# A change to a kernel

A Trainium2 kernel in Tile for eight cores. Each change is traced through the code before it is run; then its result is given, and at the end why.

## The inputs

From the reference program:

~~~python
kernel_name = 'mk_flamingo_gated_d1_seqx_r4_4e4fe0'
~~~

The reference program's inputs, by name, type and shape, before any split over the cores:

~~~text
x: bfloat16 [2, 1024, 256]
ctx_768: bfloat16 [2, 64, 192]
g_xattn: bfloat16 [1]
g_ffn: bfloat16 [1]
L0_xattn_g_x: bfloat16 [256]
L0_xattn_b_x: bfloat16 [256]
L0_xattn_g_c: bfloat16 [192]
L0_xattn_b_c: bfloat16 [192]
L0_xattn_Wq: bfloat16 [256, 1024]
L0_xattn_Wk: bfloat16 [192, 1024]
L0_xattn_Wv: bfloat16 [192, 1024]
L0_xattn_Wo: bfloat16 [1024, 256]
L0_ffn_router_w: bfloat16 [256, 8]
L0_ffn_router_b: bfloat16 [8]
L0_ffn_w1: bfloat16 [8, 256, 512]
L0_ffn_b1: bfloat16 [8, 512]
L0_ffn_w2: bfloat16 [8, 512, 256]
L0_ffn_b2: bfloat16 [8, 256]
L0_ffn_sw1: bfloat16 [2, 256, 512]
L0_ffn_sb1: bfloat16 [2, 512]
L0_ffn_sw2: bfloat16 [2, 512, 256]
L0_ffn_sb2: bfloat16 [2, 256]
~~~

## The kernel

This version passes the check below.

~~~python
import contextlib
import concourse.tile as tile
import concourse.bass as bass
from concourse import mybir
from concourse.libnrt import PhysicalAddress, get_dma_mask_from_physical, logical_to_physical_core_id
BF = mybir.dt.bfloat16
F32 = mybir.dt.float32
A = mybir.AluOpType
AF = mybir.ActivationFunctionType
AX = mybir.AxisListType
EPS = 1e-5
def input_shard_spec():
    return {
        "x": ("core_a", ("core_b", "hbm"), None),
        "ctx_768": ("core_a", None, None),
    }
def kernel(tc, ins, outs):
    nc = tc.nc
    out = outs[0]
    x_d, ctx_d = ins["x"], ins["ctx_768"]
    I = lambda n: ins["L0_xattn_" + n]
    Fi = lambda n: ins["L0_ffn_" + n]
    mm = nc.tensor.matmul
    V, S, G, T = nc.vector, nc.scalar, nc.gpsimd, nc.tensor
    SY = nc.sync
    pid = nc.partition_id(engines=[mybir.EngineType.SP, mybir.EngineType.Activation])
    parts = [slice(0, 192), slice(192, 256)]
    with tc.sbuf_pool(name="sb", bufs=1) as sb:
        x_sb = sb.tile([128, 2, 256], BF, name="x_sb")
        SY.dma_start(out=x_sb[:], in_=x_d[0].rearrange("(p t) d -> p t d", t=2))
        c_sb = sb.tile([64, 192], BF, name="c_sb")
        S.dma_start(out=c_sb[:], in_=ctx_d[0])
        vx = sb.tile([128, 2, 2], F32, name="vx")
        vc = sb.tile([96, 2, 2], F32, name="vc")
        vcb = sb.tile([96, 2, 2], BF, name="vcb")
        for i in range(2):
            G.dma_start(out=vx[:, i, :], in_=I(("g_x", "b_x")[i])[:].rearrange("(p j) -> p j", j=2))
        wq = sb.tile([128, 2, 1024], BF, name="wq")
        SY.dma_start(out=wq[:], in_=I("Wq").rearrange("(p j) m -> p j m", j=2))
        for i in range(2):
            SY.dma_start(out=vcb[:, i, :], in_=I(("g_c", "b_c")[i])[:].rearrange("(p j) -> p j", j=2))
        wk = sb.tile([96, 2, 1024], BF, name="wk")
        SY.dma_start(out=wk[:], in_=I("Wk").rearrange("(p j) m -> p j m", j=2))
        tgr = sb.tile([128, 2], BF, name="tgr")
        SY.dma_start(out=tgr[:, 0:1], in_=ins["g_xattn"][:].unsqueeze(0).broadcast_to([128, 1]))
        SY.dma_start(out=tgr[:, 1:2], in_=ins["g_ffn"][:].unsqueeze(0).broadcast_to([128, 1]))
        wv = sb.tile([96, 2, 1024], BF, name="wv")
        SY.dma_start(out=wv[:], in_=I("Wv").rearrange("(p j) m -> p j m", j=2))
        wo = sb.tile([128, 8, 256], BF, name="wo")
        for hf in range(2):
            SY.dma_start(out=wo[64 * hf:64 * hf + 64],
                         in_=I("Wo")[512 * hf:512 * hf + 512].rearrange("(q p) d -> p q d", p=64))
        warm = sb.tile([128, 512], BF, name="warm")
        V.memset(warm[:], 0.0)
        epst = sb.tile([128, 2], F32, name="epst")
        V.memset(epst[:, 0:1], EPS * EPS)
        V.memset(epst[:, 1:2], EPS)
        idb = sb.tile([128, 128], BF, name="idb")
        V.memset(idb[:], 1.0)
        G.affine_select(out=idb[:], in_=idb[:], pattern=[[-1, 128]], compare_op=A.is_equal,
                        fill=0.0, base=0, channel_multiplier=1)
        mhalf = sb.tile([128, 2], F32, name="mhalf")
        G.memset(mhalf[:], -0.5)
        iota = sb.tile([128, 8], F32, name="iota")
        G.iota(iota[:], pattern=[[1, 8]], base=0, channel_multiplier=0, allow_small_or_imprecise_dtypes=True)
        blk = sb.tile([128, 128], BF, name="blk")
        V.memset(blk[:], 0.0)
        V.memset(blk[0:64, 0:64], 1.0)
        V.memset(blk[64:128, 64:128], 1.0)
        vB = sb.tile([128, 8, 128], BF, name="vB")
        V.memset(vB[:], 0.0)
        cT = sb.tile([128, 256], BF, name="cT")
        G.memset(cT[:], 1.0)
        land = [sb.tile([128, n, 256], BF, name=f"land{i}") for i, n in enumerate((7, 3, 4))]
        negm = sb.tile([128, 2, 2, 128], BF, name="negm")
        V.memset(negm[:], 0.0)
        sel0 = sb.tile([128, 8], BF, name="sel0")
        sel = sb.tile([128, 4, 2, 64], BF, name="sel")
        G.tensor_tensor(out=sel0[:], in0=idb[:, 0:8], in1=idb[:, 64:72], op=A.add)
        G.tensor_copy(out=sel[:], in_=sel0[:].rearrange("p (a b) -> p b a", a=2).unsqueeze(3).broadcast_to([128, 4, 2, 64]))
        for x in land:
            G.tensor_copy(out=x[:, 0, 0:1], in_=sel[:, 0, 0, 0:1])
        cbs = [sb.tile([128, 128], BF, name=f"cb{t}") for t in range(2)]
        for cb in cbs:
            V.memset(cb[:], 0.0)
        S.preload_act_table_set("natural_log_exp_and_others")
        rbb = sb.tile([128, 8], BF, name="rbb")
        SY.dma_start(out=rbb[:], in_=Fi("router_b")[:].unsqueeze(0).broadcast_to([128, 8]))
        rw = sb.tile([128, 2, 8], BF, name="rw")
        SY.dma_start(out=rw[:], in_=Fi("router_w").rearrange("(p j) e -> p j e", j=2))
        b1r = sb.tile([128, 512], BF, name="b1r")
        V.memset(b1r[:], 0.0)
        SY.dma_start(out=b1r[0:2, :], in_=Fi("sb1")[:])
        SY.dma_start(out=b1r[2:10, :], in_=Fi("b1")[:])
        w1s = sb.tile([128, 2, 2, 512], BF, name="w1s")
        SY.dma_start(out=w1s[:], in_=Fi("sw1").rearrange("e (p j) h -> p e j h", j=2))
        b2r = sb.tile([128, 256], BF, name="b2r")
        V.memset(b2r[:], 0.0)
        SY.dma_start(out=b2r[0:8, :], in_=Fi("b2")[:])
        SY.dma_start(out=b2r[8:10, :], in_=Fi("sb2")[:])
        w2s = sb.tile([128, 2, 4, 256], BF, name="w2s")
        SY.dma_start(out=w2s[:], in_=Fi("sw2").rearrange("e (k p) d -> p e k d", p=128))
        w1t, w2t = [], []
        for g in range(4):
            a = sb.tile([128, 2, 2, 512], BF, name=f"w1_{g}")
            b = sb.tile([128, 2, 4, 256], BF, name=f"w2_{g}")
            SY.dma_start(out=a[:], in_=Fi("w1")[2 * g:2 * g + 2].rearrange("e (p j) h -> p e j h", j=2))
            SY.dma_start(out=b[:], in_=Fi("w2")[2 * g:2 * g + 2].rearrange("e (k p) d -> p e k d", p=128))
            w1t.append(a)
            w2t.append(b)
        W1 = lambda e: w1s[:, e] if e < 2 else w1t[(e - 2) // 2][:, e % 2]
        W2 = lambda e: w2s[:, e] if e < 2 else w2t[(e - 2) // 2][:, e % 2]
        def stats(src, dst, nm):
            np_ = src.shape[0]
            st = sb.tile([np_, 6], F32, name=nm + "st")
            V.bn_stats(out=st[:], in_=src)
            V.bn_aggr(out=dst, in_=st[:])
        E = mybir.EngineType
        with tc.psum_pool(name="psA", bufs=1) as ps, contextlib.ExitStack() as order:
            def bank(nm, shape=(128, 512), dt=F32, tag="b", bufs=4):
                return ps.tile(list(shape), dt, name=nm, tag=tag, bufs=bufs)
            def small(nm, shape, dt):
                return ps.tile(list(shape), dt, name=nm, tag="tr", bufs=3)
            idle = [bank("idle", tag="f", bufs=1)]
            def fill(n, cols=128):
                for _ in range(n):
                    mm(idle[-1][:, 0:cols], lhsT=warm[:, 0:128], rhs=warm[:, 0:cols], start=True, stop=True)
            def rstd(mv, scale, eps):
                ln = sb.tile(list(mv.shape), F32, name="ln")
                S.activation(out=ln[:], in_=mv, func=AF.Ln, scale=scale, bias=eps)
                S.activation(out=mv, in_=ln[:], func=AF.Exp, scale=-0.5)
            order.enter_context(tc.manual_schedule(engines={E.PE, E.DVE, E.Activation}))
            fill(8, 512)
            mvx = sb.tile([128, 2, 2], F32, name="mvx")
            mvc = sb.tile([64, 2], F32, name="mvc")
            xn = sb.tile([128, 2, 256], BF, name="xn")
            xnT = sb.tile([128, 2, 256], BF, name="xnT")
            cn = sb.tile([64, 192], BF, name="cn")
            cnT = sb.tile([96, 2, 64], BF, name="cnT")
            stx = sb.tile([128, 2, 6], F32, name="stx")
            def norm_x(t):
                V.tensor_scalar(out=xn[:, t, :], in0=x_sb[:, t, :], scalar1=mvx[:, t, 0:1], scalar2=mvx[:, t, 1:2],
                                op0=A.subtract, op1=A.mult)
            def turn_x(t):
                px = [small("px", [128, 128], BF) for j in range(2)]
                for j in range(2):
                    T.transpose(out=px[j][:], in_=xn[:, t, j::2], identity=idb[:])
                V.tensor_scalar(out=xnT[:, 0, t * 128:(t + 1) * 128], in0=px[0][:],
                                scalar1=vx[:, 0, 0:1], scalar2=vx[:, 1, 0:1], op0=A.mult, op1=A.add)
                S.activation(out=xnT[:, 1, t * 128:(t + 1) * 128], in_=px[1][:], func=AF.Identity,
                             bias=vx[:, 1, 1:2], scale=vx[:, 0, 1:2])
            G.tensor_copy(out=vc[:], in_=vcb[:])
            V.bn_stats(out=stx[:, 0, :], in_=x_sb[:, 0, :])
            V.bn_aggr(out=mvx[:, 0, :], in_=stx[:, 0, :])
            rstd(mvx[:, 0, 1:2], 1.0 + EPS, epst[:, 0:1])
            stats(c_sb[:], mvc[:], "c")
            rstd(mvc[:, 1:2], 1.0, epst[0:64, 1:2])
            norm_x(0)
            V.bn_stats(out=stx[:, 1, :], in_=x_sb[:, 1, :])
            V.tensor_scalar(out=cn[:], in0=c_sb[:], scalar1=mvc[:, 0:1], scalar2=mvc[:, 1:2],
                            op0=A.subtract, op1=A.mult)
            turn_x(0)
            V.bn_aggr(out=mvx[:, 1, :], in_=stx[:, 1, :])
            rstd(mvx[:, 1, 1:2], 1.0 + EPS, epst[:, 0:1])
            qT = sb.tile([128, 8, 256], BF, name="qT")
            kT = sb.tile([128, 8, 64], BF, name="kT")
            def queries(t, half, evac):
                pq = bank("pq", (128, 4, 128))
                for i in range(4):
                    m = half * 4 + i
                    for j in range(2):
                        mm(pq[:, i, :], lhsT=wq[:, j, m * 128:(m + 1) * 128], rhs=xnT[:, j, t * 128:(t + 1) * 128],
                           start=(j == 0), stop=(j == 1))
                for i in range(0, 4, 4 // len(evac)):
                    n = 4 // len(evac)
                    m = half * 4 + i
                    evac[i // n](out=qT[:, m:m + n, t * 128:(t + 1) * 128], in_=pq[:, i:i + n, :])
            def keys(half, evac):
                pk = bank("pk", (128, 4, 64))
                for i in range(4):
                    m = half * 4 + i
                    for j in range(2):
                        mm(pk[:, i, :], lhsT=wk[:, j, m * 128:(m + 1) * 128], rhs=cnT[:, j, :],
                           start=(j == 0), stop=(j == 1))
                evac(out=kT[:, half * 4:half * 4 + 4, :], in_=pk[:])
            def values(hh, evac):
                pv = small("pv", [128, 512], F32)
                r = slice(64 * hh, 64 * hh + 64)
                for j in range(2):
                    mm(pv[r, :], lhsT=cnT[:, j, :], rhs=wv[:, j, hh * 512:(hh + 1) * 512], start=(j == 0),
                       stop=(j == 1), tile_position=(0, 64 * hh))
                return lambda: evac(out=vB[r, :, r], in_=pv[r, :].rearrange("p (a b) -> p a b", b=64))
            pc = small("pc", [96, 2, 64], BF)
            for j in range(2):
                T.transpose(out=pc[:, j, :], in_=cn[:, j::2], identity=idb[0:64, 0:64])
            for j in range(2):
                V.tensor_scalar(out=cnT[:, j, :], in0=pc[:, j, :], scalar1=vc[:, 0, j:j + 1],
                                scalar2=vc[:, 1, j:j + 1], op0=A.mult, op1=A.add)
            queries(0, 0, [S.copy])
            norm_x(1)
            queries(0, 1, [V.tensor_copy])
            keys(0, S.copy)
            keys(1, S.copy)
            turn_x(1)
            nmT = sb.tile([128, 2, 2, 128], BF, name="nmT")
            aT = sb.tile([128, 2, 2, 4, 128], BF, name="aT")
            oT = sb.tile([128, 2, 4, 256], BF, name="oT")
            oS = sb.tile([128, 2, 2, 4, 2, 64], BF, name="oS")
            psm, pT, pd, po, recs = {}, {}, {}, {}, {}
            def scores(t, parities):
                for s in parities:
                    psm[t, s] = bank("psm", (128, 8, 64))
                for p in range(8):
                    for s in parities:
                        r = slice(64 * s, 64 * s + 64)
                        mm(psm[t, s][:, p, :], lhsT=qT[r, p, t * 128:(t + 1) * 128], rhs=kT[r, p, :],
                           start=True, stop=True, tile_position=(64 * s, 0))
            def row_max(t, s):
                V.tensor_reduce(out=negm[:, t, s, 64 * s:64 * s + 8], in_=psm[t, s][:], axis=AX.X, op=A.max, negate=True)
            def turn_max(t, s, evac):
                pn = small("pn", [128, 128], BF)
                T.transpose(out=pn[:], in_=negm[:, t, s], identity=idb[:])
                evac(out=nmT[:, t, s, :], in_=pn[:])
            def scores_T(t, s):
                pT[t, s] = bank("pT", (128, 4, 128))
                r = slice(64 * s, 64 * s + 64)
                for m in range(4):
                    for hf in range(2):
                        mm(pT[t, s][64 * hf:64 * hf + 64, m, :], lhsT=kT[r, hf * 4 + m, :],
                           rhs=qT[r, hf * 4 + m, t * 128:(t + 1) * 128], start=(m == 0), stop=False,
                           tile_position=(64 * s, 64 * hf), skip_group_check=True)
            def probs(t, s):
                for m in range(4):
                    mm(pT[t, s][:, m, :], lhsT=sel[:, m].rearrange("p a b -> p (a b)"),
                       rhs=nmT[:, t, s, :], start=False, stop=(m == 3), skip_group_check=True)
            def exps(t, s):
                S.activation(out=aT[:, t, s], in_=pT[t, s][:], func=AF.Exp, scale=0.125)
            def weigh(t, s):
                pd[t, s] = small("pd", [128, 4, 2], F32)
                recs[t, s] = sb.tile([128, 4, 2], F32, name=f"rec{t}{s}")
                for m in range(4):
                    mm(pd[t, s][:, m, :], lhsT=aT[:, t, s, m, :], rhs=blk[:, ::64], start=True, stop=True)
                po[t, s] = small("po", [128, 4, 2, 64], F32) if (t, s) != (1, 1) else \
                    bank("po", [128, 4, 2, 64], tag="f", bufs=1)
                for m in range(4):
                    mm(po[t, s][:, m], lhsT=aT[:, t, s, m, :], rhs=vB[:, 2 * m + s, :], start=True, stop=True)
            def invert(t, s):
                V.reciprocal(out=recs[t, s][:], in_=pd[t, s][:])
            def normalize(t, s, m0=0, m1=4):
                V.tensor_tensor(out=oS[:, t, s, m0:m1], in0=po[t, s][:, m0:m1],
                                in1=recs[t, s][:, m0:m1].unsqueeze(3).broadcast_to([128, m1 - m0, 2, 64]), op=A.mult)
            def turn_rows(t, s, evac, m0=0, m1=4, cut=4):
                pt = small("pt", [128, m1 - m0, 128], BF)
                for m in range(m0, m1):
                    T.transpose(out=pt[:, m - m0, :], in_=oS[:, t, s, m].rearrange("p a b -> p (a b)"), identity=idb[:])
                for m in range(m0, m1, cut):
                    n = min(m + cut, m1)
                    evac(out=oT[:, s, m:n, t * 128:(t + 1) * 128], in_=pt[:, m - m0:n - m0])
            x2 = sb.tile([128, 2, 256], F32, name="x2")
            xfT = sb.tile([128, 2, 256], BF, name="xfT")
            mvf = sb.tile([128, 2, 2], F32, name="mvf")
            pw = {}
            def project(t, s, m0=0, m1=4):
                if s == 0 and m0 == 0:
                    pw[t] = bank("pw", (128, 256), tag="f", bufs=1) if t == 0 else small("pw", [128, 256], F32)
                for m in range(m0, m1):
                    mm(pw[t][:], lhsT=oT[:, s, m, t * 128:(t + 1) * 128], rhs=wo[:, 2 * m + s, :],
                       start=(s == 0 and m == 0), stop=(s == 1 and m == 3))
            def residual(t):
                V.scalar_tensor_tensor(out=x2[:, t, :], in0=pw[t][:], scalar=tg[:, 0:1], in1=x_sb[:, t, :],
                                       op0=A.mult, op1=A.add)
            def moments(t):
                stats(x2[:, t, :], mvf[:, t, :], f"f{t}")
                V.tensor_scalar(out=mvf[:, t, 1:2], in0=mvf[:, t, 1:2], scalar1=EPS, scalar2=None, op0=A.add)
                G.tensor_tensor(out=mvf[:, t, 1:2], in0=mvf[:, t, 1:2], in1=mhalf[:, 0:1], op=A.pow)
            xfs = {}
            def norm(t):
                xfs[t] = sb.tile([128, 256], BF, name=f"xf{t}")
                V.tensor_scalar(out=xfs[t][:], in0=x2[:, t, :], scalar1=mvf[:, t, 0:1], scalar2=mvf[:, t, 1:2],
                                op0=A.subtract, op1=A.mult)
            def turn_norm(t, evac):
                pf = small("pf", [128, 2, 128], BF)
                for j in range(2):
                    T.transpose(out=pf[:, j, :], in_=xfs[t][:, j::2], identity=idb[:])
                evac(out=xfT[:, :, t * 128:(t + 1) * 128], in_=pf[:])
            tg = sb.tile([128, 2], F32, name="tg")
            htg2 = sb.tile([128, 1], F32, name="htg2")
            gdum = sb.tile([128, 1], F32, name="gdum")
            b1T = sb.tile([128, 4, 10], F32, name="b1T")
            gate_steps = iter([
                lambda: V.tensor_scalar(out=tg[:], in0=tg[:], scalar1=1.0, scalar2=None, op0=A.add),
                lambda: V.reciprocal(out=tg[:], in_=tg[:]),
                lambda: V.tensor_scalar(out=tg[:], in0=tg[:], scalar1=-2.0, scalar2=1.0, op0=A.mult, op1=A.add),
                lambda: V.tensor_scalar(out=htg2[:], in0=tg[:, 1:2], scalar1=0.5, scalar2=None, op0=A.mult)])
            gate_step = lambda: next(gate_steps)()
            scores(0, (0, 1))
            row_max(0, 0)
            row_max(0, 1)
            values(0, S.copy)()
            take_v = values(1, S.copy)
            scores_T(0, 0)
            turn_max(0, 0, S.copy)
            take_v()
            V.tensor_scalar(out=tg[:], in0=tgr[:], scalar1=40.0, scalar2=None, op0=A.min)
            S.activation(out=tg[:], in_=tg[:], func=AF.Exp, scale=2.0)
            q10 = []
            queries(1, 0, [lambda **kw: q10.append(kw)])
            turn_max(0, 1, V.tensor_copy)
            V.tensor_copy(**q10[0])
            gate_step()
            probs(0, 0)
            exps(0, 0)
            scores_T(0, 1)
            probs(0, 1)
            exps(0, 1)
            gate_step()
            weigh(0, 0)
            invert(0, 0)
            queries(1, 1, [S.copy])
            weigh(0, 1)
            normalize(0, 0, 0, 2)
            normalize(0, 0, 2, 4)
            invert(0, 1)
            gate_step()
            gate_step()
            turn_rows(0, 0, S.copy, cut=2)
            normalize(0, 1, 0, 2)
            normalize(0, 1, 2, 4)
            scores(1, (0, 1))
            turn_rows(0, 1, S.copy, 0, 2)
            project(0, 0, 0, 2)
            turn_rows(0, 1, S.copy, 2, 4)
            row_max(1, 0)
            project(0, 0, 2, 4)
            row_max(1, 1)
            project(0, 1)
            residual(0)
            stats(x2[:, 0, :], mvf[:, 0, :], "f0")
            turn_max(1, 0, S.copy)
            scores_T(1, 0)
            turn_max(1, 1, S.copy)
            probs(1, 0)
            exps(1, 0)
            scores_T(1, 1)
            probs(1, 1)
            rstd(mvf[:, 0, 1:2], 1.0, epst[:, 1:2])
            exps(1, 1)
            S.activation(out=gdum[:], in_=aT[:, 1, 1, 3, 127:128], func=AF.Gelu)
            pbt = small("pbt", [128, 4, 128], BF)
            for k in range(4):
                T.transpose(out=pbt[:, k, :], in_=b1r[:, k * 128:(k + 1) * 128], identity=idb[:])
            norm(0)
            V.tensor_copy(out=b1T[:], in_=pbt[:, :, 0:10])
            idle.append(bank("idle2", tag="f", bufs=1))
            fill(4)
            turn_norm(0, V.tensor_copy)
            weigh(1, 0)
            invert(1, 0)
            acc = sb.tile([128, 2, 256], F32, name="acc")
            outb = sb.tile([128, 2, 256], BF, name="outb")
            comb = sb.tile([128, 2, 8], F32, name="comb")
            with tc.sbuf_pool(name="hb", bufs=6) as hb:
                hs = {}
                def gelu(e, h, ph, ks):
                    for i, k in enumerate(ks):
                        S.activation(out=h[:, k, :], in_=ph[:, i, :], func=AF.Gelu, bias=b1T[:, k, e:e + 1])
                def up(e, t=None):
                    n = 256 if t is None else 128
                    rhs = xfT[:] if t is None else xfT[:, :, t * 128:(t + 1) * 128]
                    hs[e, t] = h = hb.tile([128, 4, n], BF, name="h", tag="h")
                    per = 512 // n
                    for q in range(4 // per):
                        ph = bank("ph", (128, per, n))
                        for i in range(per):
                            k = q * per + i
                            for j in range(2):
                                mm(ph[:, i, :], lhsT=W1(e)[:, j, k * 128:(k + 1) * 128], rhs=rhs[:, j, :],
                                   start=(j == 0), stop=(j == 1))
                        gelu(e, h, ph, range(q * per, q * per + per))
                rt = {}
                def router(t):
                    pr = small("prt", [128, 8], F32)
                    for j in range(2):
                        mm(pr[:], lhsT=xfT[:, j, t * 128:(t + 1) * 128], rhs=rw[:, j, :], start=(j == 0), stop=(j == 1))
                    gt = sb.tile([128, 8], F32, name=f"gt{t}")
                    V.tensor_tensor(out=gt[:], in0=pr[:], in1=rbb[:], op=A.add)
                    mx = sb.tile([128, 8], F32, name=f"mx{t}")
                    V.max(out=mx[:], in_=gt[:])
                    ix = sb.tile([128, 8], mybir.dt.uint32, name=f"ix{t}")
                    V.max_index(out=ix[:], in_max=mx[:], in_values=gt[:])
                    ixf = sb.tile([128, 2], F32, name=f"ixf{t}")
                    V.tensor_copy(out=ixf[:], in_=ix[:, 0:2])
                    rt[t] = mx, ixf, sb.tile([128, 4], F32, name=f"pe{t}")
                    V.tensor_scalar(out=rt[t][2][:, 0:1], in0=mx[:, 0:1], scalar1=mx[:, 1:2], scalar2=None, op0=A.subtract)
                def squash(t):
                    pe = rt[t][2]
                    S.activation(out=pe[:, 1:2], in_=pe[:, 0:1], func=AF.Tanh, scale=0.5)
                def weights(t):
                    mx, ixf, pe = rt[t]
                    V.tensor_scalar(out=pe[:, 2:3], in0=pe[:, 1:2], scalar1=0.5, scalar2=0.5, op0=A.mult, op1=A.add)
                    V.tensor_scalar(out=pe[:, 3:4], in0=pe[:, 1:2], scalar1=-0.5, scalar2=0.5, op0=A.mult, op1=A.add)
                    o1 = sb.tile([128, 8], F32, name=f"o1{t}")
                    V.tensor_scalar(out=o1[:], in0=iota[:], scalar1=ixf[:, 0:1], scalar2=pe[:, 2:3], op0=A.is_equal, op1=A.mult)
                    o2 = sb.tile([128, 8], F32, name=f"o2{t}")
                    V.tensor_scalar(out=o2[:], in0=iota[:], scalar1=ixf[:, 1:2], scalar2=pe[:, 3:4], op0=A.is_equal, op1=A.mult)
                    V.tensor_tensor(out=o1[:], in0=o1[:], in1=o2[:], op=A.add)
                    V.tensor_scalar(out=comb[:, t, :], in0=o1[:], scalar1=tg[:, 1:2], scalar2=None, op0=A.mult)
                    cb = cbs[t]
                    V.tensor_scalar(out=cb[:, 0:8], in0=o1[:], scalar1=2.0, scalar2=None, op0=A.mult)
                def turn_comb(t):
                    pct = small("pct", [128, 128], BF)
                    T.transpose(out=pct[:], in_=cbs[t][:], identity=idb[:])
                    V.tensor_copy(out=cT[0:8, t * 128:(t + 1) * 128], in_=pct[0:8, :])
                ysh = bank("ysh", (128, 256), tag="f", bufs=1)
                def biases(y, t, cols, **kw):
                    mm(y, lhsT=cT[:, t * 128:(t + 1) * 128], rhs=b2r[:, cols], skip_group_check=True, **kw)
                def down(e, t):
                    y = ysh if e < 2 else small("y", [128, 256], F32)
                    for k in range(4):
                        mm(y[:], lhsT=hs[e, t][:, k, :], rhs=W2(e)[:, k, :],
                           start=(k == 0 and e != 1), stop=(k == 3 and e > 1), skip_group_check=True)
                    if e > 1:
                        V.scalar_tensor_tensor(out=(outb if (e, t) == (9, 0) else acc)[:, t, :], in0=y[:],
                                               scalar=comb[:, t, e - 2:e - 1],
                                               in1=(x2 if e == 2 else acc)[:, t, :], op0=A.mult, op1=A.add)
                def shared():
                    biases(ysh[:], 0, slice(0, 256), start=False, stop=True)
                    V.scalar_tensor_tensor(out=acc[:, 0, :], in0=ysh[:], scalar=htg2[:, 0:1], in1=acc[:, 0, :],
                                           op0=A.mult, op1=A.add)
                def shared_last():
                    for cols in parts:
                        y = small("y", [128, cols.stop - cols.start], F32)
                        biases(y[:], 1, cols, start=True, stop=False)
                        for e in range(2):
                            for k in range(4):
                                mm(y[:], lhsT=hs[e, 1][:, k, :], rhs=W2(e)[:, k, cols], start=False,
                                   stop=(e == 1 and k == 3), skip_group_check=True)
                        V.scalar_tensor_tensor(out=outb[:, 1, cols], in0=y[:], scalar=htg2[:, 0:1],
                                               in1=acc[:, 1, cols], op0=A.mult, op1=A.add)
                up(0, 0)
                weigh(1, 1)
                normalize(1, 0)
                invert(1, 1)
                normalize(1, 1)
                up(1, 0)
                turn_rows(1, 0, V.tensor_copy)
                up(2, 0)
                turn_rows(1, 1, V.tensor_copy)
                router(0)
                down(0, 0)
                project(1, 0)
                project(1, 1)
                squash(0)
                up(3, 0)
                residual(1)
                moments(1)
                down(1, 0)
                weights(0)
                norm(1)
                work = [(e, 0) for e in range(2, 7)] + [(e, 1) for e in range(2, 5)] \
                    + [(e, 0) for e in range(7, 10)] + [(e, 1) for e in (5, 6, 7, 8, 9, 0, 1)]
                for i, w in enumerate(work):
                    for n in [i + 2] if i < 13 else [i + 2, i + 3] if i == 13 else [i + 3]:
                        if n < len(work):
                            up(*work[n])
                    if w == (4, 0):
                        turn_norm(1, V.tensor_copy)
                    if w[0] > 1:
                        down(*w)
                    if w == (5, 0):
                        router(1)
                    if w == (6, 0):
                        squash(1)
                        weights(1)
                    if w == (3, 1):
                        turn_comb(0)
                    if w == (6, 1):
                        turn_comb(1)
                    if w == (7, 0):
                        shared()
                shared_last()
                order.close()
        out_r = out[:, :, :].flatten().rearrange("(r p t d) -> t p r d", r=8, p=128, t=2)
        whole = [slice(0, 256)]
        sends = [(0, whole, range(1, 8)), (1, whole, range(1, 4)), (1, parts, range(4, 8))]
        with tc.collective(replica_groups=[list(range(8))], shared_outs=[x[:] for x in land], sems=len(sends)) as cc:
            for arm in tc.SwitchCoreId([mybir.EngineType.Pool], n=128):
                rank = arm.logical % 8
                first = arm.logical - rank
                dst = logical_to_physical_core_id(first)
                pa = PhysicalAddress.from_phys(dst)
                if rank:
                    mask = get_dma_mask_from_physical(arm.pa.phys, dst)
                    for (t, cuts, ranks), to, sem in zip(sends, land, cc.sems):
                        for cols in cuts if rank in ranks else []:
                            cc.remote_dma(to[:, rank - ranks[0], cols], outb[:, t, cols], remote_sem=sem,
                                          pid=pa.pnc, routing_id=pa.rid, dma_engine_mask=mask)
                else:
                    cc.wait_entry_barrier(synchronizes=[x[:] for x in land])
                    for (t, cuts, ranks), to, sem in zip(sends, land, cc.sems):
                        inc = sum(get_dma_mask_from_physical(logical_to_physical_core_id(first + r), dst).bit_count()
                                  for r in ranks) * len(cuts)
                        cc.wait_inc(sem, inc, acquire=[to[:]])
        with tc.If(pid == 0):
            for t in range(2):
                nc.scalar.dma_start(out=out_r[t, :, 0, :], in_=outb[:, t, :])
                for (u, cuts, ranks), to in zip(sends, land):
                    if u == t:
                        (nc.sync if cuts is whole else nc.scalar).dma_start(out=out_r[t, :, ranks[0]:ranks[-1] + 1, :], in_=to[:])
~~~

## The check

Each version is built for the chip and then run in the instruction-level simulator with its race detector on. The run must end, and the outputs must be finite and agree with the reference within bounds. A version can fail by a data race, a semaphore race, a deadlock, NaN or inf, wrong values, a read of memory that it has not written, or a refusal by the build. The simulator fills memory that was never written with NaN and refuses most reads of bytes that still belong to an earlier tile. Tile gives a tile its slot at its first write; tiles of one tag take their slots in the order in which the code first writes them, while other ready work may be reordered; a deadlock over slots is found when the kernel is built.

## Change 1, to the kernel above

~~~diff
--- before.py
+++ after.py
@@ -271,8 +271,7 @@
                                        op0=A.mult, op1=A.add)
             def moments(t):
                 stats(x2[:, t, :], mvf[:, t, :], f"f{t}")
-                V.tensor_scalar(out=mvf[:, t, 1:2], in0=mvf[:, t, 1:2], scalar1=EPS, scalar2=None, op0=A.add)
-                G.tensor_tensor(out=mvf[:, t, 1:2], in0=mvf[:, t, 1:2], in1=mhalf[:, 0:1], op=A.pow)
+                G.tensor_scalar(out=mvf[:, t, 1:2], in0=mvf[:, t, 1:2], scalar1=EPS, scalar2=-0.5, op0=A.add, op1=A.pow)
             xfs = {}
             def norm(t):
                 xfs[t] = sb.tile([128, 256], BF, name=f"xf{t}")
@@ -335,7 +334,7 @@
             row_max(1, 1)
             project(0, 1)
             residual(0)
-            stats(x2[:, 0, :], mvf[:, 0, :], "f0")
+            moments(0)
             turn_max(1, 0, S.copy)
             scores_T(1, 0)
             turn_max(1, 1, S.copy)
@@ -343,7 +342,6 @@
             exps(1, 0)
             scores_T(1, 1)
             probs(1, 1)
-            rstd(mvf[:, 0, 1:2], 1.0, epst[:, 1:2])
             exps(1, 1)
             S.activation(out=gdum[:], in_=aT[:, 1, 1, 3, 127:128], func=AF.Gelu)
             pbt = small("pbt", [128, 4, 128], BF)
~~~

### Trace

1. The hunks in order.
 - Hunk 1: in `moments`, the DVE add of EPS and the Pool `tensor_tensor` pow with `mhalf` become one Pool `tensor_scalar` with add then pow, in place on `mvf[:, t, 1:2]`, a [128,1] F32 column in SBUF.
 - Hunk 2: for row tile 0, `stats(x2[:, 0, :], mvf[:, 0, :], "f0")` becomes `moments(0)`.
 - Hunk 3: drops `rstd(mvf[:, 0, 1:2], 1.0, epst[:, 1:2])`, which is two ACT instructions and one `ln` tile. No PSUM bank, PSUM tag or hand-written semaphore is touched.

2. Hunk 1, arithmetic. The old value was (var + EPS), then pow with `mhalf`, which `G.memset(mhalf[:], -0.5)` sets to -0.5. The new operands are `scalar1=EPS, scalar2=-0.5, op0=A.add, op1=A.pow`. With op0 applied first, the result is (var + 1e-5)^-0.5, the same value. Reversed operands would give -0.5 as base, but the file's other two-op calls, such as `scalar1=-2.0, scalar2=1.0, op0=A.mult, op1=A.add` for 1 - 2/(e+1), show that op0 runs on the stream with scalar1 and op1 takes that result with scalar2.

3. Can pow meet a base that gives NaN? The variance from `bn_aggr` is not negative and EPS is positive, so the base is at least about 1e-5 and the result at most about 316. Finite.

4. Is the operand legal on Pool? `mvf` is `sb.tile([128, 2, 2], F32)` in SBUF, so the rule that GpSimd has no PSUM access is not met here. The dtype is F32 and no accumulation is involved. Pool pow already runs in the printed code through `tensor_tensor`. The remaining difference is the two-immediate `tensor_scalar` form on Pool; the Trainium skill does not say whether that form with pow is accepted there. That stays a residual risk, with no printed line against it.

5. Hunk 1 for t=1: writer and reader. `bn_aggr` on DVE writes `mvf[:, 1, :]`, Pool then reads and rewrites column 1, and `norm(1)` on DVE reads `mvf[:, 1, 0:1]` and `mvf[:, 1, 1:2]`. Is the DVE to Pool edge ordered? Both accesses go through the tile `mvf`, and Tile draws RAW and WAW edges from the access history and emits the semaphores. The removed DVE add took no hand-written wait with it. On Pool, each core reads and writes its own 16 partitions in place, so the Trainium skill's warning in the GPSIMD Engine Reference about partitions that a different core wrote does not apply.

6. Hunk 2, t=0. `stats` inside `moments` gets `f"f{t}"` = "f0", so the tile is `f0st`, the same name as before, and it is created once. `moments` is defined above the call. `mvf` is allocated before both, and `residual(0)` writes `x2[:, 0, :]` just ahead. `moments(1)` later makes `f1st`; no name is repeated.

7. Hunk 3: who makes the reciprocal deviation for `norm(0)` now? The Pool instruction in `moments(0)`, traced before `norm(0)`. The old formula was exp(-0.5·ln(var·1.0 + EPS)), with `epst[:, 1:2]` memset to EPS, so the formula agrees. If EPS were still added by another step it would count twice, but `norm` only subtracts the mean and multiplies.

8. Could the new cross-engine edge close a cycle? `manual_schedule` fixes PE, DVE and Activation, not Pool. DVE runs bn_aggr(0), later `turn_max` consumers and `norm(0)`; the Pool op needs only bn_aggr(0). Earlier Pool work consists of setup copies, memsets and `G.tensor_copy(out=vc[:], in_=vcb[:])`, which need DMAs and early memsets only. Pool work for tile 1 needs `x2[:, 1]`, which depends on later compute. In code order moments(0) is first; were Pool to take the tile-1 op first, it would not be ready, since its inputs come from DVE after `norm(0)`. No cycle.

9. Slots and ACT neighbours. The tag `ln` with bufs=1 loses its last user; the earlier three are unaffected. On ACT, `exps(1, 1)` now follows `exps(1, 0)` directly; each reads its own `pT` bank after `probs`. Both are Exp, so no table need arises from the missing Ln. `mhalf` is written and never read, which reads no unwritten byte. `epst[:, 1:2]` is still read through `epst[0:64, 1:2]`.

10. Weighing. No ordering, slot or value fault was found. The riskiest new access is the Pool rewrite of `mvf[:, 0, 1:2]` between DVE's `bn_aggr` and `norm(0)`, closed by Tile's tracking of `mvf`, and by `scalar1=EPS, scalar2=-0.5, op0=A.add, op1=A.pow` for the value. A build refusal of that form on Pool is the only rival. Forecast: it should pass.

Verdict before the run: it passes the check (chance of passing: 81 in 100).

### Result

The version was refused by the build.

~~~text
AssertionError: tensor_scalar on nc.gpsimd: op0=add and op1=pow must each be one of bypass, add, subtract, mult, max, min, is_equal, is_gt, is_ge, is_le, is_lt, the Pool engine's TENSOR_SCALAR op set (neuron-cc: NCC_IXCG966 "Instruction engine check failed (Pool)"; a bit-vector op pair is a Vector-engine-only form there, NCC_IBIR766). not_equal and the bit-vector ops run on nc.vector.tensor_scalar; divide, pow, mod and abs_max on neither engine's tensor_scalar
~~~

## Trying a fix

Step 4 of the trace left open whether Pool takes the two-immediate form with pow. The message settles it: `op1=A.pow` is outside the set for `G.tensor_scalar` in `moments`, while `op0=add` is inside it. It puts pow on neither engine's `tensor_scalar`, so the pow must return to `G.tensor_tensor` with `mhalf`.

~~~diff
--- before.py
+++ after.py
@@ -272,5 +272,6 @@
             def moments(t):
                 stats(x2[:, t, :], mvf[:, t, :], f"f{t}")
-                G.tensor_scalar(out=mvf[:, t, 1:2], in0=mvf[:, t, 1:2], scalar1=EPS, scalar2=-0.5, op0=A.add, op1=A.pow)
+                G.tensor_scalar(out=mvf[:, t, 1:2], in0=mvf[:, t, 1:2], scalar1=EPS, scalar2=None, op0=A.add)
+                G.tensor_tensor(out=mvf[:, t, 1:2], in0=mvf[:, t, 1:2], in1=mhalf[:, 0:1], op=A.pow)
             xfs = {}
             def norm(t):
~~~

The add keeps an operation that the message lists for Pool, and the pow takes the `tensor_tensor` form that the passing kernel already built. Both row tiles still get their deviation on Pool through `moments`, and `mhalf` is filled early. Each core rereads only its own partitions, and Tile tracks `mvf`. The new risk is the single-operation `tensor_scalar` on Pool with `scalar2=None`, and a slot or order fault for row tile 0 that the refusal hid; both look small. Chance of passing: 90 in 100.

The patched version passed the check.

The run confirms that the build takes both Pool calls and that row tile 0 through `moments(0)` keeps the check; nothing ran on a chip, and no hunk was tested alone. The patch cures the fault and gives up the fold into one Pool instruction. The try's "must return to `G.tensor_tensor`" is too strong: the message bars pow only in `tensor_scalar`, and the printed `rstd` reaches the value by Ln and Exp.

## Why change 1 failed

An ALU op is legal per instruction and per engine. That rule, and the set that decides this case, come from the message. The call is reached first through the added `moments(0)`, but `moments(1)` would have met the same refusal. Before the change these lines were protected because the power was a Pool `tensor_tensor` with its exponent in a tile. Where the add ran did not matter, since add is in the listed Pool set and the patched version runs it there. The build raises the refusal, and its message ties it to neuron-cc's own engine check, NCC_IXCG966.

On a chip. The build refuses this version, so no program exists and nothing reaches a chip.

The trace in hindsight. Step 4 went wrong. It noted that "Pool pow already runs in the printed code through `tensor_tensor`", named the two-immediate form as the open point, and left it as a residual risk. Step 10 then ranked it below a pass.

`tensor_tensor` and `tensor_scalar` are different instructions, and an ALU op accepted by one is not thereby accepted by the other. The printed code gave a warning. The passing kernel splits EPS and the power over two engines and keeps a [128, 2] tile, filled by `G.memset(mhalf[:], -0.5)`, only to supply a constant exponent. Every `tensor_scalar` in the kernel before the change is issued on `V` and uses add, subtract, mult, min or is_equal, and none uses pow. This pointed to a missing form, though the op list itself stands only in the message.

The deciding points of steps 2, 5 and 7, on the value and on who writes it before `norm`, hold on reading. The refused build tests none of them, but the patched version keeps hunks 2 and 3 and passed. Step 8 has a false detail: it gives DVE `turn_max` consumers after `bn_aggr` of tile 0, but `turn_max(1, 0, S.copy)` and `turn_max(1, 1, S.copy)` evacuate on ACT. Its list of earlier Pool work also leaves out `G.iota`, `G.affine_select` and the `G.tensor_tensor` that fills `sel0`. None of these slips creates a cycle.

To carry over. When a change moves an ALU op to another instruction or another engine, as in folding a Pool `tensor_tensor` into a `tensor_scalar` with immediates, check each op against the new instruction's own op set on that engine. Pow accepted in Pool's `tensor_tensor` says nothing for `tensor_scalar`, and a constant tile kept only as an exponent is a hint that the immediate form may be refused.
